# A change to a kernel

A Trainium2 kernel in raw Bass. Each change is traced through the code before it is run; then its result is given, and at the end why.

## The inputs

From the reference program:

~~~python
kernel_name = 'mk_adaln_ffn_d1_seqx_r4_4c2e21'
~~~

The reference program's inputs, by name, type and shape:

~~~text
x: float32 [8, 512, 256]
itok_B_0_6: int32 [8]
L0_cond_down_w: float32 [8, 256, 128]
L0_cond_down_b: float32 [8, 128]
L0_cond_up_w: float32 [8, 128, 256]
L0_cond_up_b: float32 [8, 256]
L0_cond_ln_g: float32 [8, 256]
L0_cond_ln_b: float32 [8, 256]
L0_ffn_w_gate: float32 [768, 256]
L0_ffn_w_up: float32 [768, 256]
L0_ffn_w_down: float32 [256, 768]
~~~

## The kernel

This version passes the check below.

~~~python
from contextlib import ExitStack
import concourse.bass as bass
from concourse import mybir
P = 128
F32 = mybir.dt.float32
I16 = mybir.dt.int16
I32 = mybir.dt.int32
ALU = mybir.AluOpType
ACT = mybir.ActivationFunctionType
AX = mybir.AxisListType
BLOCK = 32
W_QMAX = 7.0
A_QMAX = 32767.0
TINY = 1e-12
LN_EPS = 1e-5
SIG_STEPS = 65536.0
INT_ROUND = 1.5 * 2.0 ** 23
def adaln_ffn_kernel(nc, x, profile, down_w, down_b, up_w, up_b, ln_g, ln_b, w_gate, w_up, w_down, out):
    T, S, H = x.shape
    NPROF, _, K = down_w.shape
    I = w_gate.shape[0]
    Q = S // P
    HC, IC = H // P, I // P
    NPAIR = IC // 2
    TE = HC * S
    TI = IC * S
    HALF = TI // 2
    WN = HC * I
    KEEP = T // 2
    UPS_BESIDE_GATE, UMAX_BESIDE_GATE, SPREAD_H_AT, HABS_BESIDE_UP = 16, 11, 6, 6
    assert S == 512 and K == P and IC % 2 == 0 and T % 4 == 0 and Q % 2 == 0
    x_t = x.rearrange("t (p q) h -> t p (q h)", q=Q)
    out_t = out.rearrange("t (p q) h -> t p (q h)", q=Q)
    spill = nc.dram_tensor("up_spill", [KEEP, P, TI], F32, kind="Internal").ap()
    with ExitStack() as ctx:
        def sb(name, shape, dt=F32):
            return ctx.enter_context(nc.sbuf_tensor(name, shape, dt))
        def sem(name):
            return ctx.enter_context(nc.semaphore(name))
        gbuf = sb("gbuf", [P, (T + 1) * TI])
        wgT = gbuf[:, 0:WN]
        CQ = T * TE
        UQ0 = CQ - HALF
        ubuf = sb("ubuf", [P, CQ + KEEP * TI])
        wuT = sb("wuT", [P, WN])
        wdT = sb("wdT", [P, WN])
        gint = sb("gint", [P, 2, HALF], I16)
        NPC = 1 + 2 * HC
        ids = sb("ids", [NPROF, T], I32)
        hot = sb("hot", [NPROF, T])
        prof_i = sb("prof_i", [NPROF, 1], I32)
        prof = sb("prof", [NPROF, 1])
        sc = sb("sc", [P, 32])
        mx = sb("mx", [P, 3 * T])
        mx2 = sb("mx2", [P, 2 * T + 1])
        top = sb("top", [P, T + 1])
        topi = sb("topi", [P, 1], I16)
        pm = sb("pm", [P, 2])
        row = sb("row", [1, 2])
        ones = sb("ones", [1, P])
        ident = sb("ident", [P, P])
        ps = ctx.enter_context(nc.psum_tensor("ps", [P, 8, 512], F32))
        h16 = gbuf[:, 0:T * TI].bitcast(I16)
        uq16 = ubuf[:, UQ0:UQ0 + T * HALF].bitcast(I16)
        def hq(t, half):
            return h16[:, bass.ds(2 * TI * t + HALF * half, HALF)]
        def habs(t):
            return h16[:, 2 * TI * t + TI:2 * TI * (t + 1)]
        def freed(t):
            return gbuf[:, TI * t + HALF:TI * (t + 1)]
        def gtile(t, half=None):
            o = TI * t + TI
            return gbuf[:, bass.ds(o, TI)] if half is None else gbuf[:, bass.ds(o + HALF * half, HALF)]
        def uslot(s):
            return ubuf[:, bass.ds(CQ + TI * s, TI)]
        at = [WN]
        def cut(buf, n):
            at[0] += n
            return buf[:, at[0] - n:at[0]]
        xs = [cut(gbuf, TE) for _ in range(T)]
        wd = [cut(gbuf, HC * K) for _ in range(T)]
        wu = [cut(gbuf, H) for _ in range(T)]
        bu = [cut(gbuf, H) for _ in range(T)]
        xT = [cut(gbuf, TE) for _ in range(2)]
        xb = [cut(gbuf, TE) for _ in range(2)]
        ys = [cut(gbuf, TE) for _ in range(2)]
        yn = [cut(gbuf, TE) for _ in range(2)]
        zT = [cut(gbuf, S) for _ in range(2)]
        prows = cut(gbuf, K + 2 * H)[0:NPROF, :]
        NB = WN // BLOCK
        wscale = cut(gbuf, 3 * 2 * NB).rearrange("p (m k n) -> p m k n", m=3, k=2)
        stats = cut(gbuf, 2 * Q * 6).rearrange("p (s q n) -> p s q n", s=2, q=Q)
        assert at[0] <= (T + 1) * TI
        at[0] = CQ
        wnat = [cut(ubuf, WN) for _ in range(3)]
        wdeq = [cut(ubuf, WN) for _ in range(3)]
        pcols = cut(ubuf, NPC * T).rearrange("p (n t) -> p n t", t=T)
        mv = cut(ubuf, 2 * Q * 2).rearrange("p (s q n) -> p s q n", s=2, q=Q)
        rstd = cut(ubuf, 2 * Q).rearrange("p (s q) -> p s q", s=2)
        half_neg = cut(ubuf, Q)
        assert at[0] <= CQ + KEEP * TI
        assert HALF == WN
        turn16 = [wuT[:, :].bitcast(I16), gint[:, :, :].rearrange("p a n -> p (a n)")]
        oq32 = [ubuf[:, TI * s:TI * (s + 1)] for s in range(2)]
        xr = [freed(T - 4 + s)[:, 0:TE] for s in range(2)]
        ot = [freed(T - 2 + s)[:, 0:TE] for s in range(2)]
        assert 2 * TI <= UQ0 and TE <= HALF
        back = [[ubuf[:, 0:TI]], [ubuf[:, TI:2 * TI]], [freed(0), freed(1)], [freed(2), freed(3)]]
        assert T - KEEP == len(back)
        ids_in, prow_in = sem("ids_in"), sem("prow_in")
        x_in = [sem(f"x_in{t}") for t in range(T)]
        w_in = [sem(f"w_in{t}") for t in range(T)]
        wnat_in = [sem(f"wnat_in{m}") for m in range(3)]
        const_ok, hot_ok = sem("const_ok"), sem("hot_ok")
        pcol_ps, pcol_sb = sem("pcol_ps"), sem("pcol_sb")
        xT_ps, xT_sb, z_ps, z_sb, y_ps, y_sb = (sem(n) for n in ("xT_ps", "xT_sb", "z_ps", "z_sb", "y_ps", "y_sb"))
        xb_ok, stat_ok, mv_ok, var_ok, rstd_ok, yn_ok = (sem(n) for n in ("xb_ok", "stat_ok", "mv_ok", "var_ok", "rstd_ok", "yn_ok"))
        c_ps, c_sb, cmax_ok = sem("c_ps"), sem("c_sb"), sem("cmax_ok")
        wamax_ok, wscale_ok, wint_ok, wdeq_ok, wT_ps, wT_sb = (
            sem(n) for n in ("wamax_ok", "wscale_ok", "wint_ok", "wdeq_ok", "wT_ps", "wT_sb"))
        max_ok, maxT_ps, max_row, max_bc = (sem(n) for n in ("max_ok", "maxT_ps", "max_row", "max_bc"))
        calc = sem("calc")
        cround, cq_ok = sem("cround"), sem("cq_ok")
        pair_ps = sem("pair_ps")
        pair_sb = sem("pair_sb")
        gmax_ok, umax_ok = sem("gmax_ok"), sem("umax_ok")
        gtop_ok, top_ok, neg_ok = sem("gtop_ok"), sem("top_ok"), sem("neg_ok")
        kg_ok, kh_ok, ku_ok = sem("kg_ok"), sem("kh_ok"), sem("ku_ok")
        gint_ok, sig_ok, sigq_ok, h_ok = (sem(n) for n in ("gint_ok", "sig_ok", "sigq_ok", "h_ok"))
        spilled = sem("spilled")
        reload = [sem(f"reload{i}") for i in range(T - KEEP)]
        hq_ok, habs_ok, uq_ok, uabs_ok, omax_ok = (sem(n) for n in ("hq_ok", "habs_ok", "uq_ok", "uabs_ok", "omax_ok"))
        oq16_ok, oq32_ok, o_ps, o_sb = (sem(n) for n in ("oq16_ok", "oq32_ok", "o_ps", "o_sb"))
        xr_in = [sem(f"xr_in{s}") for s in range(2)]
        stored = [sem(f"stored{s}") for s in range(2)]
        turns = [[(1, wuT, 0, 8, 6)], [(1, wuT, 8, 12, 6), (2, wdT, 0, 4, 7)], [(2, wdT, 4, 12, 6)]]
        NTURN = len(turns)
        assert IC * HC == 12
        S_C, INV_C, S_G, K_G, S_U, K_U, S_H, K_H, S_HU, S_O, K_O, S_GS, NS_G, TMP = range(14)
        def col(k):
            return sc[:, k:k + 1]
        ctx.enter_context(nc.allow_non_contiguous_dma(reason="rows of biases"))
        block = ctx.enter_context(nc.Block())
        @block.sync
        def _(sp):
            sp.dma_start(ids[:, :], profile.rearrange("(a t) -> a t", a=1).to_broadcast([NPROF, T])).then_inc(ids_in, 16)
            sp.dma_start(xs[0], x_t[0]).then_inc(x_in[0], 16)
            sp.dma_start(prows[:, 0:K], down_b).then_inc(prow_in, 16)
            sp.dma_start(prows[:, K:K + H], ln_g).then_inc(prow_in, 16)
            sp.dma_start(prows[:, K + H:K + 2 * H], ln_b).then_inc(prow_in, 16)
            sp.wait_ge(ids_in, 16)
            for t in range(T):
                r = sp.value_load(ids[0:1, t:t + 1], min_val=0, max_val=NPROF - 1)
                sp.dma_start(wd[t].rearrange("p (c k) -> p c k", c=HC),
                             down_w[bass.ds(r, 1), :, :].rearrange("a (c p) k -> p (a c) k", p=P)).then_inc(w_in[t], 16)
                sp.dma_start(wu[t], up_w[bass.ds(r, 1), :, :].rearrange("a k h -> k (a h)")).then_inc(w_in[t], 16)
                sp.dma_start(bu[t], up_b[bass.ds(r, 1), :].to_broadcast([P, H])).then_inc(w_in[t], 16)
                if t + 1 < T:
                    sp.dma_start(xs[t + 1], x_t[t + 1]).then_inc(x_in[t + 1], 16)
                for m, (after, w) in enumerate(((0, w_gate), (T - 2, w_up), (T - 1, w_down))):
                    if t == after:
                        sp.dma_start(wnat[m].rearrange("p (c k) -> p c k", k=w.shape[1]),
                                     w.rearrange("(c p) k -> p c k", p=P)).then_inc(wnat_in[m], 16)
            for n in range(KEEP):
                sp.wait_ge(pair_sb, 3 + NPAIR * (T + 1 + n))
                sp.dma_start(spill[n], uslot(n)).then_inc(spilled, 16)
                sp.wait_ge(spilled, 16 * n + 16)
            sp.wait_ge(pair_ps, 2 * T * NPAIR)
            for i, places in enumerate(back):
                if len(places) > 1:
                    sp.wait_ge(omax_ok, 2 * (i - 1))
                for k, place in enumerate(places):
                    n = TI // len(places)
                    sp.dma_start(place, spill[i][:, n * k:n * (k + 1)]).then_inc(reload[i], 16)
            sp.wait_ge(omax_ok, T - 2)
            for s in range(2):
                sp.dma_start(xr[s], x_t[s]).then_inc(xr_in[s], 16)
            with sp.Fori(0, T // 2 - 1) as k:
                for s in range(2):
                    sp.wait_ge(o_sb, 2 * k + s + 1)
                    sp.wait_ge(omax_ok, T)
                    sp.dma_start(out_t[bass.ds(2 * k + s, 1)].rearrange("a p n -> p (a n)"), ot[s]).then_inc(stored[s], 16)
                    sp.dma_start(xr[s], x_t[bass.ds(2 * k + 2 + s, 1)].rearrange("a p n -> p (a n)")).then_inc(xr_in[s], 16)
            for s in range(2):
                sp.wait_ge(o_sb, T - 2 + s + 1)
                sp.dma_start(out_t[T - 2 + s], ot[s]).then_inc(stored[s], 16)
            for s in range(2):
                sp.wait_ge(stored[s], 16 * (T // 2))
        @block.gpsimd
        def _(pool):
            pool.memset(ident[:, :], 0.0).then_inc(const_ok, 1)
            pool.wait_ge(const_ok, 1)
            pool.affine_select(out=ident[:, :], in_=ident[:, :], compare_op=ALU.not_equal, fill=1.0, base=0,
                               pattern=[[-1, P]], channel_multiplier=1).then_inc(const_ok, 1)
            pool.memset(ones[:, :], 1.0).then_inc(const_ok, 1)
            pool.memset(half_neg[:, :], -0.5).then_inc(const_ok, 1)
            pool.iota(prof_i[:, :], pattern=[[0, 1]], base=0, channel_multiplier=1).then_inc(const_ok, 1)
            def add_bias(t):
                pool.wait_ge(x_in[t], 16)
                pool.wait_ge(w_in[t], 48)
                if t >= 2:
                    pool.wait_ge(y_sb, t - 1)
                pool.tensor_tensor(xb[t % 2].rearrange("p (q h) -> p q h", q=Q),
                                   xs[t].rearrange("p (q h) -> p q h", q=Q),
                                   bu[t].rearrange("p (a h) -> p a h", a=1).to_broadcast([P, Q, H]),
                                   ALU.add).then_inc(xb_ok, 1)
            def quantise_weight(m):
                pool.wait_ge(wscale_ok, m + 1)
                wide, fine = (v.rearrange("p (n b) -> p n b", b=BLOCK) for v in (wnat[m], wdeq[m]))
                s, inv = (wscale[:, m, k, :].rearrange("p (n a) -> p n a", a=1).to_broadcast([P, NB, BLOCK]) for k in (0, 1))
                pool.tensor_tensor(fine, wide, inv, ALU.mult).then_inc(wint_ok, 1)
                pool.wait_ge(wint_ok, 3 * m - 2)
                pool.tensor_scalar(wdeq[m], wdeq[m], 1.0, INT_ROUND, ALU.mult, ALU.add).then_inc(wint_ok, 1)
                pool.wait_ge(wint_ok, 3 * m - 1)
                pool.tensor_scalar(wdeq[m], wdeq[m], -INT_ROUND, 1.0, ALU.add, ALU.mult).then_inc(wint_ok, 1)
                pool.wait_ge(wint_ok, 3 * m)
                pool.tensor_tensor(fine, fine, s, ALU.mult).then_inc(wdeq_ok, 1)
            add_bias(0)
            add_bias(1)
            for t in range(T):
                pool.wait_ge(var_ok, t + 1)
                pool.tensor_tensor(rstd[:, t % 2, :], rstd[:, t % 2, :], half_neg[:, :], ALU.pow).then_inc(rstd_ok, 1)
                if t + 2 < T:
                    add_bias(t + 2)
            quantise_weight(1)
            quantise_weight(2)
            pool.wait_ge(kg_ok, 1)
            for g in range(2 * T):
                if g >= 2:
                    pool.wait_ge(h_ok, g - 1)
                pool.tensor_scalar(gint[:, g % 2, :], gtile(g // 2, g % 2), col(K_G), -1.0, ALU.mult, ALU.mult)\
                    .then_inc(gint_ok, 1)
            pool.wait_ge(top_ok, 1)
            pool.tensor_scalar(topi[:, :], top[:, T:T + 1], col(K_G), -1.0, ALU.mult, ALU.mult).then_inc(gint_ok, 1)
            pool.wait_ge(kh_ok, 1)
            for t in range(T):
                if t:
                    pool.wait_ge(hq_ok, t)
                    pool.wait_ge(habs_ok, t)
                pool.tensor_scalar(h16[:, 2 * TI * t:2 * TI * t + TI], gtile(t), col(K_H), -1.0, ALU.mult, ALU.mult)\
                    .then_inc(hq_ok, 1)
            pool.wait_ge(ku_ok, 1)
            done = 0
            for t in range(T):
                if t >= KEEP:
                    pool.wait_ge(reload[t - KEEP], 16 * len(back[t - KEEP]))
                if t:
                    pool.wait_ge(uq_ok, done)
                    pool.wait_ge(uabs_ok, done)
                at_ = 0
                for src in ([uslot(t)] if t < KEEP else back[t - KEEP]):
                    n = src.shape[1]
                    pool.tensor_scalar(uq16[:, TI * t + at_:TI * t + at_ + n], src, col(K_U), 1.0, ALU.mult, ALU.mult)\
                        .then_inc(uq_ok, 1)
                    at_ += n
                    done += 1
        @block.scalar
        def _(act):
            def copy_xT(t):
                act.wait_ge(xT_ps, t + 1)
                if t >= 2:
                    act.wait_ge(z_ps, t - 1)
                act.activation(xT[t % 2], ps[:, 0:HC, :], ACT.Copy).then_inc(xT_sb, 1)
            def relu_z(t):
                act.wait_ge(z_ps, t + 1)
                if t >= 2:
                    act.wait_ge(y_ps, t - 1)
                act.activation(zT[t % 2], ps[:, 2, :], ACT.Relu, bias=pcols[:, 0, t:t + 1]).then_inc(z_sb, 1)
            def scale_c(t):
                act.wait_ge(c_ps, t + 1)
                for c in range(HC):
                    act.activation(ubuf[:, TE * t + S * c:TE * t + S * (c + 1)], ps[:, 5 + c, :], ACT.Identity,
                                   scale=pcols[:, 1 + c, t:t + 1], bias=pcols[:, 1 + HC + c, t:t + 1]).then_inc(c_sb, 1)
            copy_xT(0)
            act.wait_ge(pcol_ps, 1)
            act.activation(pcols[:, :, :], ps[:, 7, 0:NPC * T].rearrange("p (n t) -> p n t", t=T), ACT.Copy).then_inc(pcol_sb, 1)
            act.wait_ge(pcol_sb, 1)
            for t in range(T):
                if t + 1 < T:
                    copy_xT(t + 1)
                relu_z(t)
                if t >= 2:
                    scale_c(t - 2)
            for t in range(T - 2, T):
                scale_c(t)
            def copy_weights(r):
                act.wait_ge(wT_ps, r + 2)
                for _, wT, lo, hi, bank in turns[r]:
                    banks = (hi - lo) // 4
                    act.activation(wT[:, P * lo:P * hi], ps[:, bank:bank + banks, :].rearrange("p b n -> p (b n)"),
                                   ACT.Copy).then_inc(wT_sb, 1)
            def copy_gate(t):
                for q in range(NPAIR):
                    act.wait_ge(pair_ps, NPAIR * t + q + 1)
                    act.wait_ge(max_bc, 1)
                    act.activation(gbuf[:, bass.ds(TI + TI * t + 2 * S * q, 2 * S)], ps[:, 2 * q:2 * q + 2, :],
                                   ACT.Copy).then_inc(pair_sb, 1)
            act.wait_ge(wT_ps, 1)
            for b in range(NPAIR):
                act.activation(wgT[:, 4 * P * b:4 * P * (b + 1)], ps[:, b, :], ACT.Copy).then_inc(pair_sb, 1)
            with act.Fori(0, T - NTURN) as t:
                copy_gate(t)
            for r in range(NTURN):
                copy_weights(r)
                copy_gate(T - NTURN + r)
            def copy_up(n):
                k, q = n // NPAIR, n % NPAIR
                act.wait_ge(pair_ps, NPAIR * T + n + 1)
                if k >= KEEP and q == 0:
                    act.wait_ge(spilled, 16 * (k - KEEP + 1))
                    act.wait_ge(umax_ok, NPAIR * (k - KEEP + 1))
                o = CQ + TI * (k % KEEP) + 2 * S * q
                act.activation(ubuf[:, o:o + 2 * S], ps[:, 2 * q:2 * q + 2, :], ACT.Copy).then_inc(pair_sb, 1)
            def gate_sigmoid(g):
                act.wait_ge(gint_ok, g + 1)
                if g == 0:
                    act.wait_ge(neg_ok, 1)
                if g == 2 * T - 2:
                    act.wait_ge(gtop_ok, T)
                act.activation(gtile(g // 2, g % 2), gint[:, g % 2, :], ACT.Sigmoid, scale=col(NS_G)).then_inc(sig_ok, 1)
            def abs_h(t):
                if t == 0:
                    act.wait_ge(kh_ok, 1)
                else:
                    act.wait_ge(hq_ok, t)
                    act.wait_ge(habs_ok, t)
                act.activation(habs(t), gtile(t), ACT.Abs, scale=col(K_H)).then_inc(habs_ok, 1)
            ups = 0
            for g in range(2 * T):
                while ups < (g + 1) * UPS_BESIDE_GATE // (2 * T):
                    copy_up(ups)
                    ups += 1
                gate_sigmoid(g)
            act.wait_ge(gint_ok, 2 * T + 1)
            act.activation(top[:, T:T + 1], topi[:, :], ACT.Sigmoid, scale=col(NS_G)).then_inc(sig_ok, 1)
            heads = 0
            while ups < T * NPAIR:
                copy_up(ups)
                ups += 1
                if ups >= T * NPAIR - HABS_BESIDE_UP + 1:
                    abs_h(heads)
                    heads += 1
            done = 0
            for t in range(T):
                if t == 0:
                    act.wait_ge(ku_ok, 1)
                if t >= KEEP:
                    act.wait_ge(reload[t - KEEP], 16 * len(back[t - KEEP]))
                if t >= 2:
                    act.wait_ge(omax_ok, t - 1)
                at_ = 0
                for src in ([uslot(t)] if t < KEEP else back[t - KEEP]):
                    n = src.shape[1]
                    act.activation(turn16[t % 2][:, at_:at_ + n], src, ACT.Abs, scale=col(K_U)).then_inc(uabs_ok, 1)
                    at_ += n
                if heads < T:
                    abs_h(heads)
                    heads += 1
            def widen(k, s):
                for h in range(2):
                    act.wait_ge(oq16_ok, 4 * k + 2 * s + h + 1)
                    act.activation(oq32[s][:, HALF * h:HALF * (h + 1)], turn16[s][:, HALF * h:HALF * (h + 1)],
                                   ACT.Copy).then_inc(oq32_ok, 1)
            for s in range(2):
                widen(0, s)
            with act.Fori(1, T // 2) as k:
                for s in range(2):
                    act.wait_ge(o_ps, 2 * k + s - 1)
                    widen(k, s)
        @block.vector
        def _(dve):
            count = [0]
            def small(ins):
                count[0] += 1
                ins.then_inc(calc, 1)
                dve.wait_ge(calc, count[0])
            def reduce_abs(o, i):
                return dve.tensor_reduce(o, i, AX.X, ALU.max, apply_absolute_value=True)
            rounds = [0]
            def global_max(sources):
                rounds[0] += 1
                for k, s in enumerate(sources):
                    small(dve.reduce_max(pm[:, k:k + 1], s, AX.X))
                dve.sem_inc(max_ok, 1)
                dve.wait_ge(maxT_ps, rounds[0])
                n = len(sources)
                dve.tensor_reduce(row[:, 0:n], ps[0:1, 7, 0:n * P].rearrange("a (n p) -> a n p", p=P), AX.X,
                                  ALU.max).then_inc(max_row, 1)
                dve.wait_ge(max_bc, rounds[0])
                return [ps[:, 7, 256 + k:257 + k] for k in range(n)]
            def scale_factor(maximum, unit, s_, k_, last=None):
                small(dve.tensor_scalar(col(TMP), maximum, col(unit), 1.0 / A_QMAX, ALU.mult, ALU.mult))
                small(dve.tensor_scalar(col(s_), col(TMP), TINY, None, ALU.max))
                small(dve.reciprocal(col(TMP), col(s_)))
                ins = dve.tensor_scalar(col(k_), col(TMP), col(unit), None, ALU.mult)
                if last is None:
                    small(ins)
                else:
                    ins.then_inc(last, 1)
            dve.wait_ge(const_ok, 5)
            dve.wait_ge(ids_in, 16)
            small(dve.tensor_copy(prof[:, :], prof_i[:, :]))
            dve.tensor_scalar(hot[:, :], ids[:, :], prof[:, 0:1], None, ALU.is_equal).then_inc(hot_ok, 1)
            def weight_scales(m):
                dve.wait_ge(wnat_in[m], 16)
                reduce_abs(wscale[:, m, 1, :], wnat[m].rearrange("p (n b) -> p n b", b=BLOCK)).then_inc(wamax_ok, 1)
                dve.wait_ge(wamax_ok, m + 1)
                small(dve.tensor_scalar(wscale[:, m, 0, :], wscale[:, m, 1, :], 1.0 / W_QMAX, TINY, ALU.mult, ALU.max))
                dve.reciprocal(wscale[:, m, 1, :], wscale[:, m, 0, :]).then_inc(wscale_ok, 1)
            weight_scales(0)
            dve.wait_ge(wscale_ok, 1)
            wide, whole, fine = (v.rearrange("p (n b) -> p n b", b=BLOCK) for v in (wnat[0], gint[:, 0, :], wdeq[0]))
            ws, winv = (wscale[:, 0, k, :].rearrange("p (n a) -> p n a", a=1).to_broadcast([P, NB, BLOCK]) for k in (0, 1))
            small(dve.tensor_tensor(whole, wide, winv, ALU.mult))
            dve.tensor_tensor(fine, whole, ws, ALU.mult).then_inc(wdeq_ok, 1)
            def take_cmax(t):
                dve.wait_ge(c_sb, HC * (t + 1))
                reduce_abs(mx[:, t:t + 1], ubuf[:, TE * t:TE * (t + 1)]).then_inc(cmax_ok, 1)
            for t in range(T):
                s = t % 2
                dve.wait_ge(y_ps, t + 1)
                dve.wait_ge(xb_ok, t + 1)
                dve.tensor_tensor(ys[s], ps[:, 3:5, :].rearrange("p a n -> p (a n)"), xb[s], ALU.add).then_inc(y_sb, 1)
                dve.wait_ge(y_sb, t + 1)
                for q in range(Q):
                    dve.bn_stats(stats[:, s, q, :], ys[s][:, H * q:H * (q + 1)]).then_inc(stat_ok, 1)
                for q in range(Q):
                    dve.wait_ge(stat_ok, Q * t + q + 1)
                    ins = dve.bn_aggr(mv[:, s, q, :], stats[:, s, q, :])
                ins.then_inc(mv_ok, 1)
                dve.wait_ge(mv_ok, t + 1)
                dve.tensor_scalar(rstd[:, s, :], mv[:, s, :, 1], LN_EPS, None, ALU.add).then_inc(var_ok, 1)
                if t >= 2:
                    take_cmax(t - 2)
                dve.wait_ge(rstd_ok, t + 1)
                if t >= 2:
                    dve.wait_ge(c_ps, t - 1)
                for q in range(Q):
                    ins = dve.tensor_scalar(yn[s][:, H * q:H * (q + 1)], ys[s][:, H * q:H * (q + 1)],
                                            mv[:, s, q, 0:1], rstd[:, s, q:q + 1], ALU.subtract, ALU.mult)
                ins.then_inc(yn_ok, 1)
            for t in range(T - 2, T):
                take_cmax(t)
            dve.wait_ge(cmax_ok, T)
            cmax, = global_max([mx[:, 0:T]])
            small(dve.tensor_scalar(col(S_C), cmax, 1.0 / A_QMAX, TINY, ALU.mult, ALU.max))
            small(dve.reciprocal(col(INV_C), col(S_C)))
            with dve.Fori(0, T) as t:
                ct = ubuf[:, bass.ds(TE * t, TE)]
                dve.tensor_scalar(ct, ct, col(INV_C), INT_ROUND, ALU.mult, ALU.add).then_inc(cround, 1)
                dve.wait_ge(cround, t + 1)
                dve.tensor_scalar(ct, ct, INT_ROUND, None, ALU.subtract).then_inc(cq_ok, 1)
            for m in (1, 2):
                weight_scales(m)
            def take_gmax(t):
                for q in range(NPAIR):
                    dve.wait_ge(pair_sb, 3 + NPAIR * t + q + 1)
                    reduce_abs(mx[:, bass.ds(NPAIR * t + q, 1)],
                               gbuf[:, bass.ds(TI + TI * t + 2 * S * q, 2 * S)]).then_inc(gmax_ok, 1)
            def take_top(t):
                dve.reduce_max(top[:, bass.ds(t, 1)], gtile(t), AX.X).then_inc(gtop_ok, 1)
            with dve.Fori(0, T - 1) as t:
                take_gmax(t)
                take_top(t)
            take_gmax(T - 1)
            dve.wait_ge(gmax_ok, NPAIR * T)
            gmax, = global_max([mx[:, 0:NPAIR * T]])
            scale_factor(gmax, S_C, S_G, K_G, kg_ok)
            dve.tensor_scalar(col(NS_G), col(S_G), -1.0, None, ALU.mult).then_inc(neg_ok, 1)
            take_top(T - 1)
            dve.wait_ge(gtop_ok, T)
            dve.reduce_max(top[:, T:T + 1], top[:, 0:T], AX.X).then_inc(top_ok, 1)
            def take_umax(n):
                k, q = n // NPAIR, n % NPAIR
                dve.wait_ge(pair_sb, 3 + NPAIR * T + n + 1)
                o = CQ + TI * (k % KEEP) + 2 * S * q
                reduce_abs(mx[:, n:n + 1], ubuf[:, o:o + 2 * S]).then_inc(umax_ok, 1)
            taken = 0
            for g in range(2 * T):
                gt = gtile(g // 2, g % 2)
                dve.wait_ge(sig_ok, g + 1)
                dve.tensor_scalar(gt.bitcast(I32), gt, SIG_STEPS, SIG_STEPS - 1.0, ALU.mult, ALU.min).then_inc(sigq_ok, 1)
                dve.wait_ge(sigq_ok, g + 1)
                dve.tensor_tensor_reduce(out=gt, in0=gt.bitcast(I32), in1=gint[:, g % 2, :], scale=1.0, scalar=0.0,
                                         op0=ALU.mult, op1=ALU.max, accum_out=mx2[:, g:g + 1]).then_inc(h_ok, 1)
                while taken < (g + 1) * UMAX_BESIDE_GATE // (2 * T):
                    take_umax(taken)
                    taken += 1
            dve.wait_ge(sig_ok, 2 * T + 1)
            small(dve.tensor_scalar(top[:, 0:1].bitcast(I32), top[:, T:T + 1], SIG_STEPS, SIG_STEPS - 1.0, ALU.mult, ALU.min))
            small(dve.scalar_tensor_tensor(mx2[:, 2 * T:2 * T + 1], top[:, 0:1].bitcast(I32), -1.0, topi[:, :],
                                           ALU.mult, ALU.mult))
            small(dve.tensor_scalar(col(S_GS), col(S_G), 1.0 / SIG_STEPS, None, ALU.mult))
            dve.wait_ge(h_ok, 2 * T)
            hmax, = global_max([mx2[:, 0:2 * T + 1]])
            scale_factor(hmax, S_GS, S_H, K_H, kh_ok)
            for n in range(taken, NPAIR * T):
                take_umax(n)
            dve.wait_ge(umax_ok, NPAIR * T)
            umax, = global_max([mx[:, 0:NPAIR * T]])
            scale_factor(umax, S_C, S_U, K_U, ku_ok)
            pieces = 0
            for t in range(T):
                pieces += 1 if t < KEEP else len(back[t - KEEP])
                dve.wait_ge(habs_ok, t + 1)
                dve.wait_ge(uabs_ok, pieces)
                if t >= 1:
                    dve.wait_ge(omax_ok, t)
                dve.tensor_tensor_reduce(out=ps[:, 0:IC, :].rearrange("p b n -> p (b n)"), in0=habs(t), in1=turn16[t % 2],
                                         scale=1.0, scalar=0.0, op0=ALU.mult, op1=ALU.max,
                                         accum_out=mx2[:, t:t + 1]).then_inc(omax_ok, 1)
            dve.wait_ge(omax_ok, T)
            small(dve.tensor_scalar(col(S_HU), col(S_H), col(S_U), None, ALU.mult))
            omax, = global_max([mx2[:, 0:T]])
            scale_factor(omax, S_HU, S_O, K_O)
            def round_product(t, s):
                for h in range(2):
                    dve.scalar_tensor_tensor(turn16[s][:, HALF * h:HALF * (h + 1)], hq(t, h), col(K_O),
                                             uq16[:, bass.ds(TI * t + HALF * h, HALF)], ALU.mult, ALU.mult)\
                       .then_inc(oq16_ok, 1)
            def add_residual(k, s, wait_stored=True):
                t = 2 * k + s
                dve.wait_ge(o_ps, t + 1)
                dve.wait_ge(xr_in[s], 16 * k + 16)
                if wait_stored:
                    dve.wait_ge(stored[s], 16 * k)
                dve.scalar_tensor_tensor(ot[s], ps[:, 2 * s:2 * s + 2, :].rearrange("p a n -> p (a n)"), col(S_O),
                                         xr[s], ALU.mult, ALU.add).then_inc(o_sb, 1)
            dve.wait_ge(hq_ok, T)
            dve.wait_ge(uq_ok, pieces)
            for s in range(2):
                round_product(s, s)
            for s in range(2):
                dve.wait_ge(oq32_ok, 2 * s + 2)
                round_product(2 + s, s)
                add_residual(0, s, wait_stored=False)
            with dve.Fori(1, T // 2 - 1) as k:
                for s in range(2):
                    dve.wait_ge(oq32_ok, 4 * k + 2 * s + 2)
                    round_product(2 * k + 2 + s, s)
                    add_residual(k, s)
            for s in range(2):
                add_residual(T // 2 - 1, s)
        @block.tensor
        def _(pe):
            pe.wait_ge(const_ok, 5)
            def transpose_x(t):
                pe.wait_ge(x_in[t], 16)
                if t >= 1:
                    pe.wait_ge(xT_sb, t)
                for c in range(HC):
                    for q in range(Q):
                        ins = pe.transpose(ps[:, c, P * q:P * (q + 1)], xs[t][:, H * q + P * c:H * q + P * (c + 1)], ident[:, :])
                ins.then_inc(xT_ps, 1)
            def project_down(t):
                pe.wait_ge(w_in[t], 48)
                pe.wait_ge(xT_sb, t + 1)
                if t >= 1:
                    pe.wait_ge(z_sb, t)
                for c in range(HC):
                    ins = pe.matmul(ps[:, 2, :], wd[t][:, K * c:K * (c + 1)], xT[t % 2][:, S * c:S * (c + 1)],
                                    start=c == 0, stop=c == HC - 1)
                ins.then_inc(z_ps, 1)
            def project_up(t):
                pe.wait_ge(z_sb, t + 1)
                if t >= 1:
                    pe.wait_ge(y_sb, t)
                for q in range(Q):
                    ins = pe.matmul(ps[:, 3 + q // 2, H * (q % 2):H * (q % 2 + 1)], zT[t % 2][:, P * q:P * (q + 1)],
                                    wu[t], start=True, stop=True)
                ins.then_inc(y_ps, 1)
            def transpose_y(t):
                pe.wait_ge(yn_ok, t + 1)
                if t >= 1:
                    pe.wait_ge(c_sb, HC * t)
                for c in range(HC):
                    for q in range(Q):
                        ins = pe.transpose(ps[:, 5 + c, P * q:P * (q + 1)], yn[t % 2][:, H * q + P * c:H * q + P * (c + 1)], ident[:, :])
                ins.then_inc(c_ps, 1)
            transpose_x(0)
            pe.wait_ge(prow_in, 48)
            pe.wait_ge(hot_ok, 1)
            for n in range(NPC):
                ins = pe.matmul(ps[:, 7, T * n:T * (n + 1)], prows[:, P * n:P * (n + 1)], hot[:, :], start=True, stop=True)
            ins.then_inc(pcol_ps, 1)
            for t in range(T):
                if t + 1 < T:
                    transpose_x(t + 1)
                project_down(t)
                project_up(t)
                if t >= 2:
                    transpose_y(t - 2)
            for t in range(T - 2, T):
                transpose_y(t)
            def turn_weight(m, lo, hi, bank):
                pe.wait_ge(wdeq_ok, m + 1)
                for n in range(lo, hi):
                    if m < 2:
                        c, j = n // IC, n % IC
                        src = wdeq[m][:, H * j + P * c:H * j + P * (c + 1)]
                    else:
                        j, c = n // HC, n % HC
                        src = wdeq[m][:, I * c + P * j:I * c + P * (j + 1)]
                    ins = pe.transpose(ps[:, bank + (n - lo) // 4, P * ((n - lo) % 4):P * ((n - lo) % 4 + 1)], src, ident[:, :])
                return ins
            turn_weight(0, 0, IC * HC, 0).then_inc(wT_ps, 1)
            rounds = [0]
            def spread_max(n):
                rounds[0] += 1
                pe.wait_ge(max_ok, rounds[0])
                for k in range(n):
                    ins = pe.transpose(ps[0:1, 7, P * k:P * (k + 1)], pm[:, k:k + 1], ident[:, :])
                ins.then_inc(maxT_ps, 1)
                pe.wait_ge(max_row, rounds[0])
                pe.matmul(ps[:, 7, 256:256 + n], ones[:, :], row[:, 0:n], start=True, stop=True).then_inc(max_bc, 1)
            spread_max(1)
            pe.wait_ge(pair_sb, 3)
            def project(wT, position, counted, pairs=range(NPAIR)):
                for q in pairs:
                    pe.wait_ge(pair_sb, NPAIR * counted + q + 1)
                    for j in (2 * q, 2 * q + 1):
                        for c in range(HC):
                            ins = pe.matmul(ps[:, j, :], wT[:, I * c + P * j:I * c + P * (j + 1)],
                                            ubuf[:, bass.ds(TE * position + S * c, S)], start=c == 0, stop=c == HC - 1)
                    ins.then_inc(pair_ps, 1)
            with pe.Fori(0, T - NTURN) as t:
                pe.wait_ge(cq_ok, t + 1)
                project(wgT, t, t)
            copied = 0
            for r in range(NTURN):
                if r:
                    pe.wait_ge(wT_sb, copied)
                for m, _, lo, hi, bank in turns[r]:
                    ins = turn_weight(m, lo, hi, bank)
                    copied += 1
                ins.then_inc(wT_ps, 1)
                pe.wait_ge(cq_ok, T - NTURN + r + 1)
                project(wgT, T - NTURN + r, T - NTURN + r)
            pe.wait_ge(wT_sb, copied)
            project(wuT, KEEP, T, range(1))
            spread_max(1)
            project(wuT, KEEP, T, range(1, NPAIR))
            with pe.Fori(1, KEEP) as n:
                project(wuT, KEEP + n, T + n)
            at_h = SPREAD_H_AT - KEEP
            with pe.Fori(0, at_h) as n:
                project(wuT, n, T + KEEP + n)
            project(wuT, at_h, T + KEEP + at_h, range(1))
            spread_max(1)
            project(wuT, at_h, T + KEEP + at_h, range(1, NPAIR))
            for n in range(at_h + 1, KEEP):
                project(wuT, n, T + KEEP + n)
            spread_max(1)
            spread_max(1)
            def project_out(k, s):
                pe.wait_ge(oq32_ok, 4 * k + 2 * s + 2)
                for q in range(Q):
                    for j in range(IC):
                        ins = pe.matmul(ps[:, 2 * s + q // 2, H * (q % 2):H * (q % 2 + 1)],
                                        oq32[s][:, S * j + P * q:S * j + P * (q + 1)],
                                        wdT[:, H * j:H * (j + 1)], start=j == 0, stop=j == IC - 1)
                ins.then_inc(o_ps, 1)
            pe.wait_ge(pair_sb, 3 + 2 * T * NPAIR)
            for s in range(2):
                project_out(0, s)
            with pe.Fori(1, T // 2) as k:
                for s in range(2):
                    pe.wait_ge(o_sb, 2 * k + s - 1)
                    project_out(k, s)
_INS = ["x", "itok_B_0_6", "L0_cond_down_w", "L0_cond_down_b", "L0_cond_up_w", "L0_cond_up_b", "L0_cond_ln_g",
        "L0_cond_ln_b", "L0_ffn_w_gate", "L0_ffn_w_up", "L0_ffn_w_down"]
def kernel(**inputs):
    import numpy as np
    import concourse.bacc as bacc
    from concourse import mybir as mb
    from concourse.bass_utils import run_bass_kernel_spmd
    nc = bacc.Bacc("TRN2", target_bir_lowering=False, num_devices=1)
    arrays, args = {}, []
    for name in _INS:
        a = np.ascontiguousarray(inputs[name])
        arrays[f"in_{name}"] = a
        args.append(nc.dram_tensor(f"in_{name}", a.shape, mb.dt.from_np(a.dtype), kind="ExternalInput").ap())
    shape = inputs["x"].shape
    args.append(nc.dram_tensor("out_0", shape, mb.dt.float32, kind="ExternalOutput").ap())
    adaln_ffn_kernel(nc, *args)
    r = run_bass_kernel_spmd(nc, [arrays], core_ids=[0])
    return r.results[0]["out_0"]
~~~

## The check

Each version is built for the chip and then run in the instruction-level simulator with its race detector on. The run must end, and the outputs must be finite and agree with the reference within bounds. A version can fail by a data race, a semaphore race, a deadlock, NaN or inf, wrong values, a read of memory that it has not written, or a refusal by the build. The simulator fills memory that was never written with NaN and refuses most reads of bytes that still belong to an earlier tile. The race detector takes semaphore waits and drains, with what follows from them, as order. Queue order serves between TensorE's matmuls and transposes, except in the row-tile case below; on another engine it does not order a compute instruction's write after an earlier compute instruction's read, whatever the distance. It also counts as data races, when nothing orders them, two engines on one PSUM bank and 32-partition quadrant, reads included; two matmuls from different row tiles of one tiling mode into one bank and quadrant; and two Pool instructions in which different Q7 cores both read or both write the same 16 partitions, the cores being counted from each operand's start partition. A wait on an engine's compute instruction covers its earlier compute instructions. Most reads of SBUF or PSUM bytes last written under another tensor's name are refused, padding included.

## Change 1, to the kernel above

~~~diff
--- before.py
+++ after.py
@@ -28,6 +28,7 @@
     WN = HC * I
     KEEP = T // 2
     UPS_BESIDE_GATE, UMAX_BESIDE_GATE, SPREAD_H_AT, HABS_BESIDE_UP = 16, 11, 6, 6
+    WARM = (16, 20, 10, 16, 10)
     assert S == 512 and K == P and IC % 2 == 0 and T % 4 == 0 and Q % 2 == 0
     x_t = x.rearrange("t (p q) h -> t p (q h)", q=Q)
     out_t = out.rearrange("t (p q) h -> t p (q h)", q=Q)
@@ -96,7 +97,7 @@
         wdeq = [cut(ubuf, WN) for _ in range(3)]
         pcols = cut(ubuf, NPC * T).rearrange("p (n t) -> p n t", t=T)
         mv = cut(ubuf, 2 * Q * 2).rearrange("p (s q n) -> p s q n", s=2, q=Q)
-        rstd = cut(ubuf, 2 * Q).rearrange("p (s q) -> p s q", s=2)
+        rstd, nmean, nmr = (cut(ubuf, 2 * Q).rearrange("p (s q) -> p s q", s=2) for _ in range(3))
         half_neg = cut(ubuf, Q)
         assert at[0] <= CQ + KEEP * TI
         assert HALF == WN
@@ -113,11 +114,12 @@
         wnat_in = [sem(f"wnat_in{m}") for m in range(3)]
         const_ok, hot_ok = sem("const_ok"), sem("hot_ok")
         pcol_ps, pcol_sb = sem("pcol_ps"), sem("pcol_sb")
+        pow_ok = sem("pow_ok")
         xT_ps, xT_sb, z_ps, z_sb, y_ps, y_sb = (sem(n) for n in ("xT_ps", "xT_sb", "z_ps", "z_sb", "y_ps", "y_sb"))
         xb_ok, stat_ok, mv_ok, var_ok, rstd_ok, yn_ok = (sem(n) for n in ("xb_ok", "stat_ok", "mv_ok", "var_ok", "rstd_ok", "yn_ok"))
         c_ps, c_sb, cmax_ok = sem("c_ps"), sem("c_sb"), sem("cmax_ok")
-        wamax_ok, wscale_ok, wint_ok, wdeq_ok, wT_ps, wT_sb = (
-            sem(n) for n in ("wamax_ok", "wscale_ok", "wint_ok", "wdeq_ok", "wT_ps", "wT_sb"))
+        wamax_ok, wscale_ok, wwhole_ok, wint_ok, wdeq_ok, wT_ps, wT_sb = (
+            sem(n) for n in ("wamax_ok", "wscale_ok", "wwhole_ok", "wint_ok", "wdeq_ok", "wT_ps", "wT_sb"))
         max_ok, maxT_ps, max_row, max_bc = (sem(n) for n in ("max_ok", "maxT_ps", "max_row", "max_bc"))
         calc = sem("calc")
         cround, cq_ok = sem("cround"), sem("cq_ok")
@@ -181,18 +183,20 @@
                     sp.wait_ge(omax_ok, T)
                     sp.dma_start(out_t[bass.ds(2 * k + s, 1)].rearrange("a p n -> p (a n)"), ot[s]).then_inc(stored[s], 16)
                     sp.dma_start(xr[s], x_t[bass.ds(2 * k + 2 + s, 1)].rearrange("a p n -> p (a n)")).then_inc(xr_in[s], 16)
-            for s in range(2):
-                sp.wait_ge(o_sb, T - 2 + s + 1)
-                sp.dma_start(out_t[T - 2 + s], ot[s]).then_inc(stored[s], 16)
-            for s in range(2):
-                sp.wait_ge(stored[s], 16 * (T // 2))
+            sp.wait_ge(o_sb, T - 1)
+            sp.dma_start(out_t[T - 2], ot[0]).then_inc(stored[0], 16)
+            for h in range(2):
+                sp.wait_ge(o_sb, T + h)
+                sp.dma_start(out_t[T - 1][:, S * h:S * (h + 1)], ot[1][:, S * h:S * (h + 1)]).then_inc(stored[1], 16)
+            sp.wait_ge(stored[0], 16 * (T // 2))
+            sp.wait_ge(stored[1], 16 * (T // 2 + 1))
         @block.gpsimd
         def _(pool):
+            pool.memset(ones[:, :], 1.0).then_inc(const_ok, 1)
             pool.memset(ident[:, :], 0.0).then_inc(const_ok, 1)
-            pool.wait_ge(const_ok, 1)
+            pool.wait_ge(const_ok, 2)
             pool.affine_select(out=ident[:, :], in_=ident[:, :], compare_op=ALU.not_equal, fill=1.0, base=0,
                                pattern=[[-1, P]], channel_multiplier=1).then_inc(const_ok, 1)
-            pool.memset(ones[:, :], 1.0).then_inc(const_ok, 1)
             pool.memset(half_neg[:, :], -0.5).then_inc(const_ok, 1)
             pool.iota(prof_i[:, :], pattern=[[0, 1]], base=0, channel_multiplier=1).then_inc(const_ok, 1)
             def add_bias(t):
@@ -219,7 +223,9 @@
             add_bias(1)
             for t in range(T):
                 pool.wait_ge(var_ok, t + 1)
-                pool.tensor_tensor(rstd[:, t % 2, :], rstd[:, t % 2, :], half_neg[:, :], ALU.pow).then_inc(rstd_ok, 1)
+                pool.tensor_tensor(rstd[:, t % 2, :], rstd[:, t % 2, :], half_neg[:, :], ALU.pow).then_inc(pow_ok, 1)
+                pool.wait_ge(pow_ok, t + 1)
+                pool.tensor_tensor(nmr[:, t % 2, :], nmean[:, t % 2, :], rstd[:, t % 2, :], ALU.mult).then_inc(rstd_ok, 1)
                 if t + 2 < T:
                     add_bias(t + 2)
             quantise_weight(1)
@@ -275,14 +281,25 @@
             act.wait_ge(pcol_ps, 1)
             act.activation(pcols[:, :, :], ps[:, 7, 0:NPC * T].rearrange("p (n t) -> p n t", t=T), ACT.Copy).then_inc(pcol_sb, 1)
             act.wait_ge(pcol_sb, 1)
-            for t in range(T):
-                if t + 1 < T:
-                    copy_xT(t + 1)
+            def normalise(t, blocks):
+                act.wait_ge(rstd_ok, t + 1)
+                if t >= 2:
+                    act.wait_ge(c_ps, t - 1)
+                for q in blocks:
+                    ins = act.activation(yn[t % 2][:, H * q:H * (q + 1)], ys[t % 2][:, H * q:H * (q + 1)], ACT.Identity,
+                                         scale=rstd[:, t % 2, q:q + 1], bias=nmr[:, t % 2, q:q + 1])
+                ins.then_inc(yn_ok, 1)
+            for t in range(T):
                 relu_z(t)
                 if t >= 2:
                     scale_c(t - 2)
-            for t in range(T - 2, T):
-                scale_c(t)
+                if t + 1 < T:
+                    copy_xT(t + 1)
+                if t >= 1:
+                    normalise(t - 1, range(Q))
+            scale_c(T - 2)
+            normalise(T - 1, range(Q // 2))
+            scale_c(T - 1)
             def copy_weights(r):
                 act.wait_ge(wT_ps, r + 2)
                 for _, wT, lo, hi, bank in turns[r]:
@@ -357,15 +374,15 @@
                     abs_h(heads)
                     heads += 1
             def widen(k, s):
-                for h in range(2):
-                    act.wait_ge(oq16_ok, 4 * k + 2 * s + h + 1)
-                    act.activation(oq32[s][:, HALF * h:HALF * (h + 1)], turn16[s][:, HALF * h:HALF * (h + 1)],
-                                   ACT.Copy).then_inc(oq32_ok, 1)
+                o, i = (v.rearrange("p (j n) -> p j n", j=IC) for v in (oq32[s], turn16[s]))
+                for q in range(Q):
+                    act.wait_ge(oq16_ok, 2 * Q * k + Q * s + q + 1)
+                    act.activation(o[:, :, P * q:P * (q + 1)], i[:, :, P * q:P * (q + 1)], ACT.Copy).then_inc(oq32_ok, 1)
             for s in range(2):
                 widen(0, s)
             with act.Fori(1, T // 2) as k:
                 for s in range(2):
-                    act.wait_ge(o_ps, 2 * k + s - 1)
+                    act.wait_ge(o_ps, 4 * k + 2 * s - 2)
                     widen(k, s)
         @block.vector
         def _(dve):
@@ -407,12 +424,17 @@
                 dve.wait_ge(wamax_ok, m + 1)
                 small(dve.tensor_scalar(wscale[:, m, 0, :], wscale[:, m, 1, :], 1.0 / W_QMAX, TINY, ALU.mult, ALU.max))
                 dve.reciprocal(wscale[:, m, 1, :], wscale[:, m, 0, :]).then_inc(wscale_ok, 1)
-            weight_scales(0)
-            dve.wait_ge(wscale_ok, 1)
-            wide, whole, fine = (v.rearrange("p (n b) -> p n b", b=BLOCK) for v in (wnat[0], gint[:, 0, :], wdeq[0]))
-            ws, winv = (wscale[:, 0, k, :].rearrange("p (n a) -> p n a", a=1).to_broadcast([P, NB, BLOCK]) for k in (0, 1))
-            small(dve.tensor_tensor(whole, wide, winv, ALU.mult))
-            dve.tensor_tensor(fine, whole, ws, ALU.mult).then_inc(wdeq_ok, 1)
+            def gate_weights(step):
+                wide, whole, fine = (v.rearrange("p (n b) -> p n b", b=BLOCK) for v in (wnat[0], gint[:, 0, :], wdeq[0]))
+                ws, winv = (wscale[:, 0, k, :].rearrange("p (n a) -> p n a", a=1).to_broadcast([P, NB, BLOCK]) for k in (0, 1))
+                if step == 0:
+                    weight_scales(0)
+                if step == 1:
+                    dve.wait_ge(wscale_ok, 1)
+                    dve.tensor_tensor(whole, wide, winv, ALU.mult).then_inc(wwhole_ok, 1)
+                if step == 2:
+                    dve.wait_ge(wwhole_ok, 1)
+                    dve.tensor_tensor(fine, whole, ws, ALU.mult).then_inc(wdeq_ok, 1)
             def take_cmax(t):
                 dve.wait_ge(c_sb, HC * (t + 1))
                 reduce_abs(mx[:, t:t + 1], ubuf[:, TE * t:TE * (t + 1)]).then_inc(cmax_ok, 1)
@@ -420,6 +442,8 @@
                 s = t % 2
                 dve.wait_ge(y_ps, t + 1)
                 dve.wait_ge(xb_ok, t + 1)
+                if t >= 2:
+                    dve.wait_ge(yn_ok, t - 1)
                 dve.tensor_tensor(ys[s], ps[:, 3:5, :].rearrange("p a n -> p (a n)"), xb[s], ALU.add).then_inc(y_sb, 1)
                 dve.wait_ge(y_sb, t + 1)
                 for q in range(Q):
@@ -429,20 +453,24 @@
                     ins = dve.bn_aggr(mv[:, s, q, :], stats[:, s, q, :])
                 ins.then_inc(mv_ok, 1)
                 dve.wait_ge(mv_ok, t + 1)
+                dve.tensor_scalar(nmean[:, s, :], mv[:, s, :, 0], -1.0, None, ALU.mult)
                 dve.tensor_scalar(rstd[:, s, :], mv[:, s, :, 1], LN_EPS, None, ALU.add).then_inc(var_ok, 1)
-                if t >= 2:
-                    take_cmax(t - 2)
-                dve.wait_ge(rstd_ok, t + 1)
-                if t >= 2:
-                    dve.wait_ge(c_ps, t - 1)
-                for q in range(Q):
-                    ins = dve.tensor_scalar(yn[s][:, H * q:H * (q + 1)], ys[s][:, H * q:H * (q + 1)],
-                                            mv[:, s, q, 0:1], rstd[:, s, q:q + 1], ALU.subtract, ALU.mult)
-                ins.then_inc(yn_ok, 1)
-            for t in range(T - 2, T):
+                gate_weights(t)
+                if t >= 3:
+                    take_cmax(t - 3)
+            dve.wait_ge(rstd_ok, T)
+            for q in range(Q // 2, Q):
+                ins = dve.tensor_scalar(yn[s][:, H * q:H * (q + 1)], ys[s][:, H * q:H * (q + 1)],
+                                        mv[:, s, q, 0:1], rstd[:, s, q:q + 1], ALU.subtract, ALU.mult)
+            ins.then_inc(yn_ok, 1)
+            for t in range(T - 3, T - 1):
                 take_cmax(t)
-            dve.wait_ge(cmax_ok, T)
-            cmax, = global_max([mx[:, 0:T]])
+            for c in range(HC):
+                dve.wait_ge(c_sb, HC * (T - 1) + c + 1)
+                reduce_abs(mx[:, T - 1 + c:T + c], ubuf[:, TE * (T - 1) + S * c:TE * (T - 1) + S * (c + 1)])\
+                    .then_inc(cmax_ok, 1)
+            dve.wait_ge(cmax_ok, T - 1 + HC)
+            cmax, = global_max([mx[:, 0:T - 1 + HC]])
             small(dve.tensor_scalar(col(S_C), cmax, 1.0 / A_QMAX, TINY, ALU.mult, ALU.max))
             small(dve.reciprocal(col(INV_C), col(S_C)))
             with dve.Fori(0, T) as t:
@@ -514,13 +542,13 @@
             omax, = global_max([mx2[:, 0:T]])
             scale_factor(omax, S_HU, S_O, K_O)
             def round_product(t, s):
-                for h in range(2):
-                    dve.scalar_tensor_tensor(turn16[s][:, HALF * h:HALF * (h + 1)], hq(t, h), col(K_O),
-                                             uq16[:, bass.ds(TI * t + HALF * h, HALF)], ALU.mult, ALU.mult)\
-                       .then_inc(oq16_ok, 1)
+                a, b = h16[:, bass.ds(2 * TI * t, TI)], uq16[:, bass.ds(TI * t, TI)]
+                for q in range(Q):
+                    o, i, j = (v.rearrange("p (j n) -> p j n", j=IC)[:, :, P * q:P * (q + 1)] for v in (turn16[s], a, b))
+                    dve.scalar_tensor_tensor(o, i, col(K_O), j, ALU.mult, ALU.mult).then_inc(oq16_ok, 1)
             def add_residual(k, s, wait_stored=True):
                 t = 2 * k + s
-                dve.wait_ge(o_ps, t + 1)
+                dve.wait_ge(o_ps, 2 * t + 2)
                 dve.wait_ge(xr_in[s], 16 * k + 16)
                 if wait_stored:
                     dve.wait_ge(stored[s], 16 * k)
@@ -531,18 +559,28 @@
             for s in range(2):
                 round_product(s, s)
             for s in range(2):
-                dve.wait_ge(oq32_ok, 2 * s + 2)
+                dve.wait_ge(oq32_ok, Q * (s + 1))
                 round_product(2 + s, s)
                 add_residual(0, s, wait_stored=False)
             with dve.Fori(1, T // 2 - 1) as k:
                 for s in range(2):
-                    dve.wait_ge(oq32_ok, 4 * k + 2 * s + 2)
+                    dve.wait_ge(oq32_ok, 2 * Q * k + Q * (s + 1))
                     round_product(2 * k + 2 + s, s)
                     add_residual(k, s)
-            for s in range(2):
-                add_residual(T // 2 - 1, s)
+            add_residual(T // 2 - 1, 0)
+            for h in range(2):
+                dve.wait_ge(o_ps, 2 * T - 1 + h)
+                dve.wait_ge(xr_in[1], 16 * (T // 2))
+                dve.wait_ge(stored[1], 16 * (T // 2 - 1))
+                dve.scalar_tensor_tensor(ot[1][:, S * h:S * (h + 1)], ps[:, 2 + h, :], col(S_O), xr[1][:, S * h:S * (h + 1)],
+                                         ALU.mult, ALU.add).then_inc(o_sb, 1)
         @block.tensor
         def _(pe):
+            def keep_clock(n):
+                for k in range(n):
+                    pe.matmul(ps[:, 6, 0:P], ones[:, :], ones[:, :], start=k == 0, stop=k == n - 1)
+            pe.wait_ge(const_ok, 1)
+            keep_clock(WARM[0])
             pe.wait_ge(const_ok, 5)
             def transpose_x(t):
                 pe.wait_ge(x_in[t], 16)
@@ -570,7 +608,7 @@
                                     wu[t], start=True, stop=True)
                 ins.then_inc(y_ps, 1)
             def transpose_y(t):
-                pe.wait_ge(yn_ok, t + 1)
+                pe.wait_ge(yn_ok, t + 1 if t < T - 1 else T + 1)
                 if t >= 1:
                     pe.wait_ge(c_sb, HC * t)
                 for c in range(HC):
@@ -584,14 +622,13 @@
                 ins = pe.matmul(ps[:, 7, T * n:T * (n + 1)], prows[:, P * n:P * (n + 1)], hot[:, :], start=True, stop=True)
             ins.then_inc(pcol_ps, 1)
             for t in range(T):
+                project_down(t)
+                if t >= 2:
+                    transpose_y(t - 2)
                 if t + 1 < T:
                     transpose_x(t + 1)
-                project_down(t)
                 project_up(t)
-                if t >= 2:
-                    transpose_y(t - 2)
-            for t in range(T - 2, T):
-                transpose_y(t)
+            transpose_y(T - 2)
             def turn_weight(m, lo, hi, bank):
                 pe.wait_ge(wdeq_ok, m + 1)
                 for n in range(lo, hi):
@@ -604,6 +641,8 @@
                     ins = pe.transpose(ps[:, bank + (n - lo) // 4, P * ((n - lo) % 4):P * ((n - lo) % 4 + 1)], src, ident[:, :])
                 return ins
             turn_weight(0, 0, IC * HC, 0).then_inc(wT_ps, 1)
+            keep_clock(WARM[1])
+            transpose_y(T - 1)
             rounds = [0]
             def spread_max(n):
                 rounds[0] += 1
@@ -614,6 +653,7 @@
                 pe.wait_ge(max_row, rounds[0])
                 pe.matmul(ps[:, 7, 256:256 + n], ones[:, :], row[:, 0:n], start=True, stop=True).then_inc(max_bc, 1)
             spread_max(1)
+            keep_clock(WARM[2])
             pe.wait_ge(pair_sb, 3)
             def project(wT, position, counted, pairs=range(NPAIR)):
                 for q in pairs:
@@ -651,15 +691,19 @@
             for n in range(at_h + 1, KEEP):
                 project(wuT, n, T + KEEP + n)
             spread_max(1)
+            pe.wait_ge(omax_ok, T - 1)
+            keep_clock(WARM[3])
             spread_max(1)
+            keep_clock(WARM[4])
             def project_out(k, s):
-                pe.wait_ge(oq32_ok, 4 * k + 2 * s + 2)
                 for q in range(Q):
+                    pe.wait_ge(oq32_ok, 2 * Q * k + Q * s + q + 1)
                     for j in range(IC):
                         ins = pe.matmul(ps[:, 2 * s + q // 2, H * (q % 2):H * (q % 2 + 1)],
                                         oq32[s][:, S * j + P * q:S * j + P * (q + 1)],
                                         wdT[:, H * j:H * (j + 1)], start=j == 0, stop=j == IC - 1)
-                ins.then_inc(o_ps, 1)
+                    if q % 2:
+                        ins.then_inc(o_ps, 1)
             pe.wait_ge(pair_sb, 3 + 2 * T * NPAIR)
             for s in range(2):
                 project_out(0, s)
~~~

### Trace

1. Hunks in order.
 - `WARM` gives matmul counts.
 - `nmean` and `nmr` are cut from `ubuf` beside `rstd`.
 - New semaphores are `pow_ok` and `wwhole_ok`.
 - The store of the last tile is split into halves on `o_sb` and `stored[1]`.
 - The `ones` memset moves first.
 - Pool adds `nmr = nmean * rstd`.
 - ACT takes over `normalise` (`ys` to `yn`, `yn_ok`) with a new order of `relu_z`, `scale_c`, `copy_xT`. Its `widen` goes by quarters.
 - DVE spreads the gate weights over t = 0..2, waits on `yn_ok`, normalises only half of the last tile, splits the last cmax, and rounds products by quarters.
 - PE gets `keep_clock` on bank 6, a new order in the adaLN loop, `transpose_y(T-1)` after the gate turn, and `o_ps` twice a tile.

2. Sizes. `T - KEEP == len(back)` gives T=8, KEEP=4. With S=512, Q=4, IC*HC=12 and two PSUM banks of xT, HC=2, H=256, IC=6, I=768, TE=1024, TI=3072, HALF=WN=1536, NPAIR=3. The `ubuf` cuts past CQ are 9216 + 40 + 16 + 24 + 4 = 9300 words, below KEEP*TI=12288. `mx[:, 0:9]` fits in 24 columns.

3. Constants. PE waits `const_ok` 1 and reads `ones`. The first increment comes from the `ones` memset, the next from the `ident` memset on the same queue. The Trainium skill calls GpSimd's queue strict FIFO, and the check lets a wait cover earlier instructions. `pool.wait_ge(const_ok, 2)` covers `ident` before `affine_select`. K=1, M=N=128 is a legal matmul shape; bank 6 is unused at that point.

4. Does Pool's or DVE's reuse of `nmean`, `rstd`, `nmr` race at t=2? DVE runs `dve.wait_ge(yn_ok, 1)` before `ys[0]`. ACT reached that increment after `act.wait_ge(rstd_ok, 1)`, which Pool raised with the `nmr` multiply. So Pool's read of `nmean[0]` and ACT's reads of `rstd[0]`, `nmr[0]`, `ys[0]` are all before DVE's rewrite. Pool's own rewrite of `nmr[0]` waits `var_ok` 3, after the same point. The unincremented `nmean` write precedes the `rstd` write that raises `var_ok`, so the wait covers it. Closed.

5. Progress. At t=0 PE does `project_down(0)` (xT_sb 1), `transpose_x(1)`, `project_up(0)` (z_sb 1). ACT does `relu_z(0)`, `copy_xT(1)`. At t=2 PE's `transpose_y(0)` needs yn_ok 1, given by ACT's `normalise(0)` at its t=1, which needs DVE's and Pool's work on tile 0. ACT's `scale_c(0)` at t=2 needs c_ps 1, given by PE before `project_up(2)`. DVE at t=3 takes cmax 0, c_sb 2. At t=7 ACT does `relu_z(7)`, `scale_c(5)`, `normalise(6)`; PE does `project_down(7)`, `transpose_y(5)`, `project_up(7)`. No cycle.

6. Last tile: is `yn_ok` still exact? ACT increments once per `normalise`, for tiles 0..6 and the first half of 7, making 8. DVE adds one through `ins.then_inc(yn_ok, 1)` after the loop, total 9. `transpose_y(7)` waits 9, which needs every increment. `transpose_y(6)`, however, waits `t + 1` = 7. Which increments can supply that 7?
 - DVE's tail needs only `dve.wait_ge(rstd_ok, T)`, meaning Pool's tile 7.
 - That needs var_ok 8 from DVE's trip t=7, which needs y_ps 8, xb_ok 8, yn_ok 6 and, for `take_cmax(4)`, c_sb 10.
 - y_ps 8 comes from `project_up(7)`, which needs z_sb 8, raised by `relu_z(7)`. On ACT that comes before `scale_c(5)` and `normalise(6)`.
 - The c_sb 10 is reached at ACT's t=6.

 Nothing in this chain waits for `normalise(6)`. With ACT at 6, DVE's tail may bring `yn_ok` to 7, and PE would then pass to `transpose_y(6)` reading `yn[0]` before ACT wrote it. The wait on 7 can be met by ACT's seventh increment or by DVE's, and DVE's increment has no order with that wait. This is a semaphore race.

7. Does DVE's tail write of `yn[1]` race with its last reader, `transpose_y(5)`? PE does that before `project_up(7)`, and DVE waited y_ps 8. It is ordered.

8. Bank 6 after the gate turn. PE order is `transpose_y(T - 2)`, `turn_weight(0, ...)`, `keep_clock(WARM[1])`, `transpose_y(T - 1)`. `transpose_y(6)` writes banks 5 and 6 and raises c_ps 7. ACT's `scale_c(6)` waits c_ps 7 and reads `ps[:, 6, :]`. `turn_weight(0)` waits only wdeq_ok 1, a DVE increment from t=2. `keep_clock` writes `ps[:, 6, 0:P]` and waits for nothing. The covering wait, `pe.wait_ge(c_sb, HC * t)` = 14, stands inside `transpose_y(7)`, after `keep_clock`. So PE's write and ACT's read of bank 6 are unordered. This data race exists on every schedule, and if PE runs ahead, ones replace 128 columns of tile 6.

9. The other keep_clocks. WARM[2] follows `spread_max(1)`, whose max_ok came after DVE's c_sb 16 wait, so ACT is done with bank 6. WARM[3] and WARM[4] use bank 6 while DVE's `tensor_tensor_reduce` writes banks 0..5; pair copies also stay in 0..5. `turn_weight(0)` writes banks 0..2: xT_sb 8 and z_sb 8 were waited by `project_down(7)` and `project_up(7)`. `turn_weight` into banks 6 and 7 later comes after these.

10. Output phase. `oq16_ok` rises 4 per tile; `widen` waits 8k + 4s + q + 1. `round_product` waits 8k + 4(s+1), all of tile 2k+s. `o_ps` rises 2 per tile: `widen` waits 4k + 2s - 2, which is tile 2(k-1)+s complete. `add_residual` waits 2t+2. The last tile waits 15 and 16, raising `o_sb` to 8 and 9, and SP waits 7, 8, 9. `stored[1]` ends at 16*5 with two last DMAs, awaited only in total. Closed.

11. Ranking. Two faults hold: the wait on `yn_ok` 7 (step 6) and the write of bank 6 (step 8). Which is met first? PE's wait at 7 precedes `transpose_y(6)`, while the bank-6 write follows 8 further transposes of y and 12 of the gate weights. DVE's tail increment should come about one normalisation chain after y_ps 8, roughly when PE is in those transposes, so before `keep_clock`. The semaphore fault is forecast as the first report, with the data race a close second. A pass is very unlikely, since neither pair has any ordering line.

Verdict before the run: it fails with a semaphore race (chance of passing: 3 in 100).

### Result

The version failed with a data race.

~~~text
PsumBankConflict: PSUM bank conflict (core 0): Activation READ(ps) and the earlier PE WRITE(ps) both use PSUM bank 6, partitions 0-31, and nothing orders them: the earlier instruction is PE instruction #205 and engine Activation is only synchronized with PE instructions through #189.
Prior Instruction I-1854 :  PE Matmult out=[dt.float32@ps_set+3072:[[4096, 128], [1, 128]]] in=[dt.float32@ones_set:[[128, 1], [1, 128]], dt.float32@ones_set:[[128, 1], [1, 128]]] start_tensor_calc=False stop_tensor_calc=False tile_size=(32, 128) tile_position=(0, 0) 
Current Instruction I-581 : ACT Activation out=[dt.float32@ubuf_set+6656:[[20480, 128], [1, 512]]] in=[dt.float32@ps_set+3072:[[4096, 128], [1, 512]], dt.float32@ubuf_set+17446:[[20480, 128], [1, 1]], dt.float32@ubuf_set+17430:[[20480, 128], [1, 1]], 0] func=ActivationFunctionType.Identity  update:S[c_sb]++1
~~~

## Trying a fix

Step 8 found this: PE #205, writing offset 3072, is `keep_clock(WARM[1])` in bank 6. I-581, writing `ubuf` offset 6656, is `scale_c(6)`, c=1; Activation is synchronized only through #189. Idle bank 7 keeps the warm-up there. Step 6's `yn_ok` fault needs a DVE wait.

~~~diff
--- before.py
+++ after.py
@@ -460,4 +460,5 @@
                     take_cmax(t - 3)
             dve.wait_ge(rstd_ok, T)
+            dve.wait_ge(yn_ok, T - 1)
             for q in range(Q // 2, Q):
                 ins = dve.tensor_scalar(yn[s][:, H * q:H * (q + 1)], ys[s][:, H * q:H * (q + 1)],
@@ -577,7 +578,7 @@
         @block.tensor
         def _(pe):
-            def keep_clock(n):
+            def keep_clock(n, bank=6):
                 for k in range(n):
-                    pe.matmul(ps[:, 6, 0:P], ones[:, :], ones[:, :], start=k == 0, stop=k == n - 1)
+                    pe.matmul(ps[:, bank, 0:P], ones[:, :], ones[:, :], start=k == 0, stop=k == n - 1)
             pe.wait_ge(const_ok, 1)
             keep_clock(WARM[0])
@@ -642,5 +643,5 @@
                 return ins
             turn_weight(0, 0, IC * HC, 0).then_inc(wT_ps, 1)
-            keep_clock(WARM[1])
+            keep_clock(WARM[1], 7)
             transpose_y(T - 1)
             rounds = [0]
~~~

Bank 7's earlier reader, the `pcols` copy, precedes every `z_sb` that PE awaits, and its next reader follows `spread_max`. DVE's tail increment now follows the seven that `transpose_y(6)` counts. ACT reaches `normalise(6)` without that tail, so the new wait should not close a cycle. The other warm-ups stay in bank 6, where their waits hold. The residual risk is a fault in the output phase that the early stop hid; a pass is likely. Chance of passing: 88 in 100.

The patched version passed the check.

The run confirms that the patched version passes the check; it was not run on a chip. By the code, bank 7 cures the reported race and the warm-up keeps its place. The `yn_ok` wait cures step 6's fault, but holds DVE's tail half until `normalise(6)` is done, an overlap that its data did not need and a semaphore of its own would keep. No run tested either hunk alone.

## Why change 1 failed

The deciding rule is the check's: two engines on one PSUM bank and quadrant need an order. Before the change, every `transpose_y` after the first waited for `c_sb` before writing bank 6, and only DVE raised `yn_ok`.

The Trainium skill's page "PSUM — Partial Sum Buffer" says that such an overlap raises `PSUM_COLLISION` and gives wrong reads. Without overlap in time, an early write still spoils 128 columns of tile 6.

The trace in hindsight. Step 8 found the reported race. Step 11 went wrong in ranking it second, on the guess that DVE's tail increment would come "roughly when PE is in those transposes". The printed code points to a later time: DVE's increment needs `bn_stats`, `bn_aggr`, Pool's `pow` and multiply for tile 7, then two DVE operations, while `yn_ok` 7 from ACT needs that DVE and Pool work for tile 6, not tile 7, with `scale_c(5)` and `normalise(6)` after `relu_z(7)`. So ACT likely supplied the 7. The message shows that PE was past that wait and into the warming matmuls with no semaphore report.

Step 6's fault is still real by the code, though no run reported it.

Step 8 also says ones replace the columns. The matmuls accumulate after `start=k == 0`, so the value climbs to 20.

To carry over. When warming matmuls are put between existing PE steps, check that the wait covering the other engine's last access to their bank stands before them, not inside the next step. When two unordered faults are found, trace what each increment depends on before ranking them by time.
